# A change to a kernel

A Trainium2 kernel in raw Bass. Each change is traced through the code before it is run; then its result is given, and at the end why.

## The inputs

The reference program's inputs, by name, type and shape:

~~~text
x: float32 [4096, 128]
adj: float32 [4096, 4096]
L0_gnn_kernel: float32 [128, 128]
L0_gnn_bias: float32 [128]
L0_gnn_beta: float32 [4096]
L0_ffn_gamma: float32 [128]
L0_ffn_beta: float32 [128]
L0_ffn_Wr: float32 [128, 8]
L0_ffn_br: float32 [8]
L0_ffn_W1: float32 [8, 128, 256]
L0_ffn_b1: float32 [8, 256]
L0_ffn_W2: float32 [8, 256, 128]
L0_ffn_b2: float32 [8, 128]
L1_gnn_W: float32 [128, 128]
L1_gnn_B: float32 [128]
L1_ffn_Wg: float32 [128, 8]
L1_ffn_bg: float32 [8]
L1_ffn_bias: float32 [8]
L1_ffn_W1: float32 [8, 128, 256]
L1_ffn_b1: float32 [8, 256]
L1_ffn_W2: float32 [8, 256, 128]
L1_ffn_b2: float32 [8, 128]
~~~

## The kernel

This version passes the check below. Parts that the changes do not touch are left out, as marked.

~~~python
import concourse.bass as bass
from concourse import mybir
from contextlib import ExitStack
def gnn_moe_two_layers(nc, x_t, adj_t, kern0, bias0, beta_t, gamma, beta_ln, wr, br, w1a, b1a, w2a, b2a,
                       wm, bm, wg, bg, gate_bias, w1b, b1b, w2b, b2b, out):
    F32, F32R, U32 = mybir.dt.float32, mybir.dt.float32r, mybir.dt.uint32
    ALU, ACT = mybir.AluOpType, mybir.ActivationFunctionType
    P = 128
    N = adj_t.shape[0]
    D = kern0.shape[0]
    E = wr.shape[1]
    H = w1a.shape[1] // E
    HC = H // P
    T = N // P
    BK = 512
    NB = N // BK
    K4 = BK // P
    EPS = 1e-5
    G = 6
    NG = 5
    S1 = 3
    S2 = 5
    assert D == P and T == G * NG + 2 and NB == 8 and HC == 2 and E == 8
    CUTOFF = 1.0
    TINY = 1e-18
    ctx = ExitStack()
    with ctx:
        def sb(name, shape, dt=F32):
            return ctx.enter_context(nc.sbuf_tensor(name, shape, dt))
        def sem(name):
            return ctx.enter_context(nc.semaphore(name))
        TB = N * 4
        ARENA = (nc.sbuf_base + 31) // 32 * 32
        sb("arena", [P, (1 + NG + S2 + 1) * N + 8])
        def at(name, offset, shape, dt=F32):
            return nc.alloc_sbuf_tensor_at(name, shape, dt, offset=offset)
        R_C = ARENA + TB
        R_R = R_C + NG * TB
        R_A = R_R + S2 * TB
        X = at("X", ARENA, [P, N])
        seed = at("seed", R_C + (NG - 1) * TB, [2 * E, E * P])
        C = at("C", R_C, [P, NG * N])
        ring = [at(f"ring{s}", R_R + s * TB, [P, N]) for s in range(1, S2)]
        ring.insert(0, at("ring0", R_A, [P, N]))
        AG = at("AG", R_R, [P, N])
        MSG = at("MSG", R_R, [P, N])
        ring1 = [at("ring1_0", R_R, [P, N]), ring[3], ring[4]]
        colsum = at("colsum", R_A, [P, N])
        BB = BK * 4
        o = R_R + 3 * TB
        NP = 4
# ... lines 52 to 57 left out
        XL = at("XL", o, [P, BK])
        XLe = at("XLe", o + BB, [P, BK])
        YS = at("YS", o + 2 * BB, [P, BK])
        AGS = at("AGS", o + 3 * BB, [P, BK])
# ... lines 62 to 64 left out
        WBY = E * H * 4
        W1h, W1l, W1raw, W2h, W2l, W2raw = [], [], [], [], [], []
        for L, o in ((0, R_R + TB), (1, R_C)):
# ... lines 68 to 72 left out
        ident = sb("ident", [P, P])
        Kw = sb("Kw", [P, D])
        Wm = sb("Wm", [P, D])
        Bm = sb("Bm", [P, D])
        B0 = sb("B0", [P, D])
# ... lines 78 to 85 left out
        b2l = [sb("b2l0", [2 * E, D], F32R), sb("b2l1", [2 * E, D], F32R)]
        btile = sb("btile", [P, T])
        scl = sb("scl", [P, T])
        ones = sb("ones", [P, 1])
        scratch = sb("scratch", [P, 1])
        tiny = sb("tiny", [P, 1])
        minus2 = sb("minus2", [P, 1])
        nhalf = sb("nhalf", [P, 8])
        euler = sb("euler", [P, K4])
        iota8 = sb("iota8", [P, E])
        xs = [sb(f"xs{s}", [P, D]) for s in range(2)]
# ... lines 97 to 101 left out
        mv = sb("mv", [P, T, 2])
        ve = sb("ve", [P, T])
        rs = sb("rs", [P, T])
# ... lines 105 to 116 left out
        bank = ctx.enter_context(nc.psum_tensor("bank", [P, 8, BK], F32))
        HB = [bank[:, 2 * s:2 * s + 2, :] for s in range(2)]
        YB = bank[:, 4, :]
        GB = bank[:, 5, :]
        MP = bank[:, 6, :]
        ME = bank[:, 7, :]
# ... lines 123 to 125 left out
        w_in = [sem("w_in0"), sem("w_in1")]
        loaded1 = [sem(f"loaded1_{s}") for s in range(S1)]
        loaded2 = [sem(f"loaded2_{s}") for s in range(S2)]
        consts = sem("consts")
        smalls = sem("smalls")
        stats_done = sem("stats_done")
        aggr_done = sem("aggr_done")
        var_ready = sem("var_ready")
        rstd_ready = sem("rstd_ready")
# ... lines 135 to 140 left out
        split1 = sem("split1")
        split2 = sem("split2")
        tile_ready = sem("tile_ready")
        summed = sem("summed")
        prod1 = sem("prod1")
        c_masked = sem("c_masked")
        c_log = sem("c_log")
        c_inverse = sem("c_inverse")
        c_square = sem("c_square")
        c_ready = sem("c_ready")
        biased = sem("biased")
        evac_a = [sem("evac_a0"), sem("evac_a1")]
        evac_v = [sem("evac_v0"), sem("evac_v1")]
        sums_ready = sem("sums_ready")
        scl_ready = sem("scl_ready")
        staged = sem("staged")
        mp_ready = sem("mp_ready")
# ... lines 158 to 182 left out
        def tile(t):
            return bass.ds(t * P, P)
        def blk(b):
            return bass.ds(b * BK, BK)
        M_PRE, M_END = 4, (3, 1)
        N_FIRST = 4
        ROUTE = 10
        def mp_no(L, b, k):
            return b * M_PRE + (L * NB * M_PRE + k)
        def me_no(L, b, k):
            return b * M_END[L] + (L * NB * M_END[0] + k)
        def n_no(L, b):
            return b + L * NB
        def expert_no(L, b, e):
            return b * E + (L * NB * E + e)
# ... lines 198 to 203 left out
        def ahead_of(b, e, par, steps):
            if e + steps < E:
                return b, e + steps, par
            return None if last(b) else (b + 1, e + steps - E, 1 - par)
        def first(b):
            return isinstance(b, int) and b == 0
        def last(b):
            return isinstance(b, int) and b == NB - 1
        params = [(Kw[:, :], kern0), (Wm[:, :], wm), (Bm[:, :], bm.partition_broadcast(P)),
                  (B0[:, :], bias0.partition_broadcast(P)), (Wrt[0][:, :], wr), (Wrt[1][:, :], wg),
                  (brt[0][:, :], br.partition_broadcast(P)), (brt[1][:, :], bg.partition_broadcast(P)),
                  (gb_bc[:, :], gate_bias.partition_broadcast(P)), (gam[:, :], gamma), (bet[:, :], beta_ln),
                  (b1t[0][:, :], b1a), (b1t[1][:, :], b1b)]
        for L, b2 in ((0, b2a), (1, b2b)):
            params += [(b2r[L][0:E, :], b2), (b2r[L][E:2 * E, :], b2)]
        PARAMS = len(params)
        block = ctx.enter_context(nc.Block())
        @block.sync
        def _(sp):
            def load_x(c):
                sp.dma_start(X[:, c * 8 * P:(c + 1) * 8 * P], x_t[:, c * 8 * P:(c + 1) * 8 * P]).then_inc(x_in[c], 16)
            def load1(t, s):
                sp.wait_ge(prod1, t + 1)
                sp.wait_ge(summed, t + 1)
                sp.dma_start(ring1[s][:, :], adj_t[tile(t), :]).then_inc(loaded1[s], 16)
            load_x(0)
            load1(0, 0)
            for c in range(1, 4):
                load_x(c)
            sp.dma_start(W1raw[0][:, :], w1a).then_inc(w_in[0], 16)
            sp.dma_start(W2raw[0][:, :], w2a).then_inc(w_in[0], 16)
            with sp.Fori(0, NG) as g:
                for k in range(G):
                    load1(g * G + (1 + k), (1 + k) % S1)
            load1(T - 1, (T - 1) % S1)
            def load2(t, s):
                sp.dma_start(ring[s][:, :], adj_t[tile(t), :]).then_inc(loaded2[s], 16)
            sp.wait_ge(w2_done, NP + E * NB)
            load2(2, 0)
            load2(3, 1)
            load2(4, 2)
            load2(5, 3)
            sp.wait_ge(me_free, NB * M_END[0])
            load2(6, 4)
            with sp.Fori(1, NG) as g:
                for k in range(1, G):
                    sp.wait_ge(prod2, g * G + (k - G + 3))
                    load2(g * G + (1 + k), k - 1)
            sp.dma_start(W1raw[1][:, :], w1b).then_inc(w_in[1], 16)
            sp.dma_start(W2raw[1][:, :], w2b).then_inc(w_in[1], 16)
            for s, t in ((0, 0), (1, T - 1)):
                sp.wait_ge(prod2, (NG - 1) * G + (s + 1) + 3)
                load2(t, s)
            def store(b):
                sp.wait_ge(me_free, me_no(1, b, 0) + 1)
                sp.dma_start(out[:, blk(b)], X[:, blk(b)]).then_inc(stored, 16)
            with sp.Fori(0, NB - 1) as b:
                store(b)
            store(NB - 1)
            sp.wait_ge(stored, 16 * NB)
        @block.gpsimd
        def _(pool):
            pool.memset(ident[:, :], 0.0).then_inc(consts, 1)
            pool.memset(seed[:, :], 0.0).then_inc(consts, 1)
            pool.memset(ones[:, :], 1.0).then_inc(consts, 1)
            pool.memset(tiny[:, :], TINY).then_inc(consts, 1)
            pool.memset(minus2[:, :], -2.0).then_inc(consts, 1)
            pool.memset(nhalf[:, :], -0.5).then_inc(consts, 1)
            pool.memset(euler[:, :], 2.718281828459045).then_inc(consts, 1)
            pool.iota(iota8[:, :], [[1, E]], base=0, channel_multiplier=0,
                      allow_small_or_imprecise_dtypes=True).then_inc(consts, 1)
            pool.wait_ge(consts, 8)
            pool.affine_select(out=ident[:, :], in_=ident[:, :], compare_op=ALU.not_equal, fill=1.0, base=0,
                               pattern=[[-1, P]], channel_multiplier=1).then_inc(consts, 1)
            v = seed[:, :].rearrange("p (e q) -> p e q", q=P)
            for r in range(2):
                if r:
                    pool.wait_ge(consts, 10)
                pool.affine_select(out=v, in_=v, compare_op=ALU.not_equal, fill=1.0, base=-E * r,
                                   pattern=[[-1, E], [0, P]], channel_multiplier=1).then_inc(consts, 1)
            for c in range(N_FIRST):
                pool.wait_ge(var_ready, c + 1)
                pool.tensor_tensor(rs[:, 8 * c:8 * c + 8], ve[:, 8 * c:8 * c + 8], nhalf[:, :],
                                   ALU.pow).then_inc(rstd_ready, 1)
            def split(L, hi, lo, raw, done):
                pool.wait_ge(w_in[L], 32)
                pool.tensor_copy(hi[:, :], raw[:, :]).then_inc(done, 1)
                pool.wait_ge(done, 2 * L + 1)
                pool.tensor_tensor(lo[:, :], raw[:, :], hi[:, :].bitcast(F32), ALU.subtract).then_inc(done, 1)
            split(0, W1h[0], W1l[0], W1raw[0], split1)
            split(0, W2h[0], W2l[0], W2raw[0], split2)
            pool.wait_ge(params_in, PARAMS * 16)
            for c in range(4):
                pool.wait_ge(tile_ready, 8 * c + 8)
                v = X[:, c * 8 * P:(c + 1) * 8 * P].rearrange("p (t d) -> p t d", d=D)
                pool.tensor_tensor(v, v, B0[:, :].unsqueeze(1).to_broadcast([P, 8, D]), ALU.add).then_inc(biased, 1)
            def power(n):
                pool.wait_ge(var_ready, n + (N_FIRST + 1))
                pool.tensor_tensor(rs[:, 0:K4], ve[:, 0:K4], nhalf[:, 0:K4], ALU.pow).then_inc(rstd_ready, 1)
            def stage(L, b):
                pool.tensor_copy(AGS[:, :], AG[:, blk(b)]).then_inc(staged, 1)
            def end(b):
                pool.wait_ge(e_var, b + 1)
# ... lines 307 to 310 left out
            def low_hidden(L, b, e):
                n = expert_no(L, b, e)
                pool.wait_ge(hi_ready, n + 1)
                for c in range(HC):
                    pool.tensor_tensor(hlo[e % NP][:, c, :], hid[e % NP][:, c, :], hhi[e % 2][:, c, :].bitcast(F32),
                                       ALU.subtract).then_inc(lo_ready, 1)
            def experts(L):
                pool.wait_ge(evac_a[L], 1)
                stage(L, 0)
                power(n_no(L, 0))
                gate_exp(L, 0)
                pool.wait_ge(evac_a[L], 4)
                pool.wait_ge(evac_v[L], 4)
                pool.wait_ge(mp_ready, mp_no(L, 0, 0) + 1)
                stage(L, 1)
                for e in range(2):
                    low_hidden(L, 0, e)
                def body(b, par):
                    for e in range(E):
                        if e == 0 and not last(b):
                            power(n_no(L, b + 1))
                        nxt = ahead_of(b, e, par, 2)
                        if nxt:
                            low_hidden(L, *nxt[:2])
                        if e == 2 and not last(b):
                            gate_exp(L, b + 1)
                        if e == 4 and L == 0 and not first(b):
                            end(b - 1)
                        if e == 5 and not last(b) and not (isinstance(b, int) and b == NB - 2):
                            pool.wait_ge(mp_ready, mp_no(L, b + 1, 0) + 1)
                            stage(L, b + 2)
                body(0, 0)
                with pool.Fori(0, (NB - 4) // 2) as g:
                    body(g * 2 + 1, 1)
                    body(g * 2 + 2, 0)
                body(NB - 3, 1)
                body(NB - 2, 0)
                body(NB - 1, 1)
                if L == 0:
                    end(NB - 1)
# ... lines 351 to 363 left out
        def _(dve):
            def settle():
                nc.vector.memset(scratch[:, :], 0.0)
            def norm_stats(n, src, factor, eps):
# ... lines 368 to 377 left out
                nc.vector.tensor_scalar(ve[:, 0:K4], mv[:, 0:K4, 1], factor, eps, ALU.mult, ALU.add).then_inc(var_ready, 1)
            def normalise(n, src):
                dve.wait_ge(rstd_ready, n + (N_FIRST + 1))
                for k in range(K4):
                    ins = nc.vector.tensor_scalar(XL[:, k * P:(k + 1) * P], src(k), mv[:, k, 0:1], rs[:, k:k + 1],
                                                  ALU.subtract, ALU.mult)
                ins.then_inc(normed, 1)
            def end_stats(b):
# ... lines 386 to 394 left out
                dve.wait_ge(e_aggr, b + 1)
                nc.vector.tensor_scalar(vee[:, :], mve[:, :, 1], EPS, None, ALU.add).then_inc(e_var, 1)
            def end_normalise(b):
                dve.wait_ge(e_rstd, b + 1)
# ... lines 399 to 401 left out
                ins.then_inc(e_normed, 1)
            def X_rows(b):
                return lambda k: X[:, tile(b * K4 + k)]
            dve.sem_inc(summed, S1)
            dve.sem_inc(gated, 2)
            def first_stats(c):
                dve.wait_ge(x_in[c], 16)
                for k in range(8):
                    t = 8 * c + k
                    ins = nc.vector.bn_stats(st[:, k, :], X[:, t * P:(t + 1) * P])
                ins.then_inc(stats_done, 1)
                dve.wait_ge(stats_done, c + 1)
                for k in range(8):
                    ins = nc.vector.bn_aggr(mv[:, 8 * c + k, :], st[:, k, :])
                ins.then_inc(aggr_done, 1)
                dve.wait_ge(aggr_done, c + 1)
                nc.vector.tensor_scalar(ve[:, 8 * c:8 * c + 8], mv[:, 8 * c:8 * c + 8, 1], EPS, None,
                                        ALU.add).then_inc(var_ready, 1)
            def small_operands():
                dve.wait_ge(params_in, PARAMS * 16)
                for L in range(2):
                    nc.vector.tensor_copy(b2h[L][:, :], b2r[L][:, :]).then_inc(smalls, 1)
                nc.vector.tensor_tensor(brt[1][:, :], brt[1][:, :], gb_bc[:, :], ALU.add).then_inc(smalls, 1)
                dve.wait_ge(smalls, 3)
                for L in range(2):
                    nc.vector.tensor_tensor(b2l[L][:, :], b2r[L][:, :], b2h[L][:, :].bitcast(F32),
                                            ALU.subtract).then_inc(smalls, 1)
                dve.wait_ge(consts, 11)
                nc.vector.tensor_copy(sel[:, :], seed[:, :]).then_inc(smalls, 1)
            first_stats(0)
            dve.wait_ge(beta_in, 16)
            dve.wait_ge(consts, 9)
            dve.wait_ge(rstd_ready, 1)
            def graph1_tile(t, s, xslot, arrivals, cached=None):
                buf = ring1[s]
                dve.wait_ge(loaded1[s], arrivals * 16)
                if cached is not None:
                    nc.vector.scalar_tensor_tensor(C[:, bass.ds(cached * N, N)], buf[:, :], CUTOFF, buf[:, :],
                                                   ALU.is_lt, ALU.mult).then_inc(c_masked, 1)
                dve.wait_ge(prod1, t + 2)
                nc.vector.tensor_scalar(xs[xslot][:, :], X[:, tile(t)], mv[:, bass.ds(t, 1), 0], rs[:, bass.ds(t, 1)],
                                        ALU.subtract, ALU.mult)
                if cached is not None:
                    dve.wait_ge(c_masked, cached + 1)
                nc.vector.scalar_tensor_tensor(buf[:, tile(t)], ident[:, :], btile[:, bass.ds(t, 1)],
                                               buf[:, tile(t)], ALU.mult, ALU.add).then_inc(tile_ready, 1)
                dve.wait_ge(tile_ready, t + 1)
                if first(t):
                    nc.vector.tensor_copy(colsum[:, :], buf[:, :]).then_inc(summed, 1)
                else:
                    dve.wait_ge(summed, t + S1)
                    nc.vector.tensor_tensor(colsum[:, :], colsum[:, :], buf[:, :], ALU.add).then_inc(summed, 1)
            def square_cached(g):
                dve.wait_ge(c_inverse, g + 1)
                v = C[:, bass.ds(g * N, N)]
                nc.vector.scalar_tensor_tensor(v, v, 2.0, v, ALU.subtract, ALU.mult).then_inc(c_square, 1)
            graph1_tile(0, 0, 0, 1)
            first_stats(1)
            def group(g):
                for k in range(G):
                    t = 1 + k
                    graph1_tile(g * G + t, t % S1, t % 2, g * 2 + (t // S1 + 1), g if k == 0 else None)
                    if k == 3:
                        square_cached(g)
                    if first(g) and k in (1, 2):
                        first_stats(1 + k)
                    if first(g) and k == 4:
                        small_operands()
                        dve.wait_ge(rstd_ready, N_FIRST)
            group(0)
            with dve.Fori(1, NG) as g:
                group(g)
            graph1_tile(T - 1, (T - 1) % S1, (T - 1) % 2, (T - 1) // S1 + 1)
            dve.wait_ge(prod1, T + S1)
            for b in range(7, 3, -1):
                nc.vector.tensor_copy(AG[:, b * BK:(b + 1) * BK], bank[:, b, :]).then_inc(evac_v[0], 1)
            dve.wait_ge(sums_ready, 1)
            nc.vector.reciprocal(scl[:, :], ME[:, 0:T]).then_inc(scl_ready, 1)
            dve.wait_ge(scl_ready, 1)
            dve.wait_ge(biased, 4)
            def gate_hidden(L, b, e):
                n = expert_no(L, b, e)
                dve.wait_ge(acted, n * 2 + 6)
                dve.wait_ge(gb_ready, n + 1)
                h = hid[e % NP]
                nc.vector.tensor_tensor(h[:, :, :], h[:, :, :],
                                        GB.unsqueeze(1).to_broadcast([P, HC, BK]), ALU.mult).then_inc(gated, 1)
            def add_graph(L, b):
                u = mp_no(L, b, 0)
# ... lines 491 to 619 left out
            square_streamed(NG * S2 + 1, 1)
            dve.wait_ge(w_in[1], 32)
            nc.vector.tensor_copy(W2h[1][:, :], W2raw[1][:, :]).then_inc(split2, 1)
            dve.wait_ge(split2, 3)
            nc.vector.tensor_tensor(W2l[1][:, :], W2raw[1][:, :], W2h[1][:, :].bitcast(F32),
                                    ALU.subtract).then_inc(split2, 1)
            dve.wait_ge(prod2, T + 2)
            for b in range(7, 3, -1):
                nc.vector.tensor_copy(AG[:, b * BK:(b + 1) * BK], bank[:, b, :]).then_inc(evac_v[1], 1)
            experts(1)
        @block.scalar
        def _(act):
            act.dma_start(btile[:, :], beta_t).then_inc(beta_in, 16)
            for dst, src in params:
                act.dma_start(dst, src).then_inc(params_in, 16)
            act.sem_inc(acted, 4)
            act.preload_act_table_set("natural_log_exp_and_others")
            act.wait_ge(consts, 8)
            for g in range(NG):
                v = C[:, g * N:(g + 1) * N]
                act.wait_ge(c_masked, g + 1)
                nc.scalar.activation(v, v, ACT.Ln, bias=tiny[:, :]).then_inc(c_log, 1)
                act.wait_ge(c_log, g + 1)
                nc.scalar.activation(v, v, ACT.Exp, scale=-1.0).then_inc(c_inverse, 1)
                act.wait_ge(c_square, g + 1)
                nc.scalar.activation(v, v, ACT.Exp, scale=-2.0, bias=minus2[:, :]).then_inc(c_ready, 1)
            act.wait_ge(prod1, T + S1)
            for b in range(4):
                nc.scalar.activation(AG[:, b * BK:(b + 1) * BK], bank[:, b, :], ACT.Copy).then_inc(evac_a[0], 1)
            def hidden(L, b, e):
                n = expert_no(L, b, e)
                act.wait_ge(w2_done, n + 1)
                for c in range(HC):
                    act.wait_ge(hid_ready, n * 2 + (c + 1))
                    nc.scalar.activation(hid[e % NP][:, c, :], HB[e % 2][:, c, :], ACT.Gelu if L == 0 else ACT.Relu,
                                         bias=b1t[L][:, e * HC + c:e * HC + c + 1]).then_inc(acted, 1)
            def high_hidden(L, b, e):
                n = expert_no(L, b, e)
                act.wait_ge(gated, n + 3)
                act.wait_ge(w2_done, n + 3)
                nc.scalar.activation(hhi[e % 2][:, :, :], hid[e % NP][:, :, :], ACT.Copy).then_inc(hi_ready, 1)
            def transposed_rows(L, b, par):
                u = mp_no(L, b, 1)
                act.wait_ge(mp_ready, u + 1)
                if L == 0:
                    nc.scalar.activation(xT[:, :], MP, ACT.Identity, scale=gam[:, :], bias=bet[:, :]).then_inc(mp_free, 1)
                else:
                    nc.scalar.activation(xT[:, :], MP, ACT.Copy).then_inc(mp_free, 1)
                act.wait_ge(mp_free, u + 1)
                nc.scalar.activation(XTh[par][:, :], xT[:, :], ACT.Copy).then_inc(xh_ready, 1)
            def transposed_gates(L, b, par):
                act.wait_ge(mp_ready, mp_no(L, b, 3) + 1)
                nc.scalar.activation(wT[par][:, :], MP[0:2 * E, :], ACT.Copy).then_inc(mp_free, 1)
            def message_rows(b):
# ... lines 674 to 681 left out
            def experts(L):
                transposed_rows(L, 0, 0)
                transposed_gates(L, 0, 0)
                hidden(L, 0, 0)
                hidden(L, 0, 1)
                high_hidden(L, 0, 0)
                hidden(L, 0, 2)
                high_hidden(L, 0, 1)
                def body(b, par):
                    ahead, behind = not last(b), not first(b)
                    for e in range(E):
                        nxt = ahead_of(b, e, par, 3)
                        if nxt:
                            hidden(L, *nxt[:2])
                        nxt = ahead_of(b, e, par, 2)
                        if nxt:
                            high_hidden(L, *nxt[:2])
                        if e == 1 and ahead:
                            transposed_rows(L, b + 1, 1 - par)
                        if e == 4 and ahead:
                            transposed_gates(L, b + 1, 1 - par)
                        if e == 6 and behind and L == 0:
                            message_rows(b - 1)
                    act.wait_ge(w2_done, expert_no(L, b, E - 1) + (NP + 1))
                    nc.scalar.activation(YS[:, :], YB, ACT.Copy).then_inc(y_out, 1)
                blocks(act, body)
                if L == 0:
                    act.preload_act_table_set("natural_log_exp_and_others")
                    invert_first(0, 0)
                    message_rows(NB - 1)
                    invert_second(0, 0)
            experts(0)
            def sensitivity(u, s):
                act.wait_ge(square, u + 1)
                nc.scalar.activation(ring[s][:, :], ring[s][:, :], ACT.Exp, scale=-2.0,
                                     bias=minus2[:, :]).then_inc(f_ready, 1)
            def stream(g):
                for s in range(S2):
# ... lines 720 to 731 left out
            sensitivity(NG * S2 + 1, 1)
            act.wait_ge(prod2, T + 2)
            for b in range(4):
                nc.scalar.activation(AG[:, b * BK:(b + 1) * BK], bank[:, b, :], ACT.Copy).then_inc(evac_a[1], 1)
            experts(1)
        @block.tensor
        def _(pe):
            pe.sem_inc(prod1, S1)
            pe.sem_inc(w2_done, NP)
            pe.sem_inc(prod2, 2)
            def product(xslot, adj, start, stop):
                for b in range(NB):
                    ins = nc.tensor.matmul(bank[:, b, :], xs[xslot][:, :], adj[:, b * BK:(b + 1) * BK],
                                           start=start, stop=stop)
                return ins
            def graph1(t, s, xslot, start=False, stop=False):
                pe.wait_ge(tile_ready, t + 1)
                product(xslot, ring1[s], start, stop).then_inc(prod1, 1)
            graph1(0, 0, 0, start=True)
            with pe.Fori(0, NG) as g:
                for k in range(G):
                    t = 1 + k
                    graph1(g * G + t, t % S1, t % 2)
            graph1(T - 1, (T - 1) % S1, (T - 1) % 2, stop=True)
            pe.wait_ge(summed, T + S1)
            pe.wait_ge(evac_v[0], 1)
            for t in range(T):
                ins = nc.tensor.matmul(ME[:, t:t + 1], colsum[:, t * P:(t + 1) * P], ones[:, :], start=True, stop=True)
            ins.then_inc(sums_ready, 1)
            def graph_rows(L, b):
                pe.wait_ge(staged, b + (NB * L + 1))
                if not (first(b) and L == 0):
                    pe.wait_ge(mp_free, mp_no(L, b, 0))
                for k in range(K4):
                    a = AGS[:, k * P:(k + 1) * P]
                    if L == 0:
                        ins = nc.tensor.matmul(MP[:, k * P:(k + 1) * P], a, Kw[:, :], start=True, stop=True)
                    else:
                        ins = nc.tensor.transpose(MP[:, k * P:(k + 1) * P], a, ident[:, :])
                ins.then_inc(mp_ready, 1)
            def transpose_rows(L, b):
                pe.wait_ge(normed, n_no(L, b) + 1)
                pe.wait_ge(mp_free, mp_no(L, b, 1))
                for k in range(K4):
                    ins = nc.tensor.transpose(MP[:, k * P:(k + 1) * P], XL[:, k * P:(k + 1) * P], ident[:, :])
                ins.then_inc(mp_ready, 1)
            def logits(L, b):
                pe.wait_ge(mp_free, mp_no(L, b, 2))
                for k in range(K4):
                    ins = nc.tensor.matmul(MP[:, k * E:(k + 1) * E], xT[:, k * P:(k + 1) * P], Wrt[L][:, :],
                                           start=True, stop=True)
                ins.then_inc(mp_ready, 1)
# ... lines 784 to 822 left out
            def gate(L, b, e, par):
# ... lines 824 to 826 left out
                nc.tensor.matmul(GB, sel[:, e * P:(e + 1) * P], wT[par][:, :], start=True,
                                 stop=True).then_inc(gb_ready, 1)
            def output_bias(L, b, par):
                if not (first(b) and L == 0):
# ... lines 831 to 845 left out
                ins.then_inc(w2_done, 1)
            def experts(L):
                pe.wait_ge(evac_v[L], 2)
                graph_rows(L, 0)
                transpose_rows(L, 0)
                logits(L, 0)
                pe.wait_ge(evac_a[L], 4)
                pe.wait_ge(evac_v[L], 4)
                pe.wait_ge(split1, 2 * L + 2)
                up(L, 0, 0, 0)
                transpose_gates(L, 0)
# ... lines 857 to 859 left out
                gate(L, 0, 1, 0)
                pe.wait_ge(split2, 2 * L + 2)
                def body(b, par):
                    ahead, behind = not last(b), not first(b)
# ... lines 864 to 906 left out
            def group(g, start=False):
                graph2_cached(g, start)
                for s in range(S2):
                    graph2_streamed(g * G + (1 + s), g * S2 + s, s)
# ... lines 911 to 918 left out
def kernel(x, adj, L0_gnn_kernel, L0_gnn_bias, L0_gnn_beta, L0_ffn_gamma, L0_ffn_beta, L0_ffn_Wr, L0_ffn_br,
# ... lines 920 to 925 left out
    N, D = np.shape(x)
    P = 128
    def rows(a):
        return np.asarray(a).reshape(N // P, P, D).transpose(1, 0, 2).reshape(P, -1)
    def up(w):
        return np.asarray(w).transpose(1, 0, 2).reshape(D, -1)
    def chunks(w):
        w = np.asarray(w)
        return w.reshape(w.shape[0], w.shape[1] // P, P, -1).transpose(2, 0, 1, 3).reshape(P, -1)
    ins = {
        "x_t": rows(x), "adj_t": np.asarray(adj).T, "kern0": L0_gnn_kernel, "bias0": L0_gnn_bias,
        "beta_t": np.asarray(L0_gnn_beta).reshape(N // P, P).T,
        "gamma": np.asarray(L0_ffn_gamma).reshape(D, 1), "beta_ln": np.asarray(L0_ffn_beta).reshape(D, 1),
        "wr": L0_ffn_Wr, "br": L0_ffn_br, "w1a": up(L0_ffn_W1), "b1a": chunks(L0_ffn_b1),
        "w2a": chunks(L0_ffn_W2), "b2a": L0_ffn_b2, "wm": L1_gnn_W, "bm": L1_gnn_B,
# ... lines 941 to 945 left out
    for name, a in ins.items():
        a = np.ascontiguousarray(a)
        arrays[f"in_{name}"] = a
        args.append(nc.dram_tensor(f"in_{name}", a.shape, mb.dt.from_np(a.dtype), kind="ExternalInput").ap())
    args.append(nc.dram_tensor("out_x", (P, N), mb.dt.float32, kind="ExternalOutput").ap())
# ... lines 951 to 955 left out
~~~

## The check

Each version is built for the chip and then run in the instruction-level simulator with its race detector on. The run must end, and the outputs must be finite and agree with the reference within bounds. A version can fail by a data race, a semaphore race, a deadlock, NaN or inf, wrong values, a read of memory that it has not written, or a refusal by the build. The simulator fills memory that was never written with NaN and refuses most reads of bytes that still belong to an earlier tile. The race detector takes semaphore waits and drains, with what follows from them, as order. Queue order serves between TensorE's matmuls and transposes, except in the row-tile case below; on another engine it does not order a compute instruction's write after an earlier compute instruction's read, whatever the distance. It also counts as data races, when nothing orders them, two engines on one PSUM bank and 32-partition quadrant, reads included; two matmuls from different row tiles of one tiling mode into one bank and quadrant; and two Pool instructions in which different Q7 cores both read or both write the same 16 partitions, the cores being counted from each operand's start partition. A wait on an engine's compute instruction covers its earlier compute instructions. Most reads of SBUF or PSUM bytes last written under another tensor's name are refused, padding included.

## Change 1, to the kernel above

~~~diff
--- before.py
+++ after.py
@@ -20,6 +20,8 @@
     NG = 5
     S1 = 3
     S2 = 5
+    NF = 3
+    Q = N // 4
     assert D == P and T == G * NG + 2 and NB == 8 and HC == 2 and E == 8
     CUTOFF = 1.0
     TINY = 1e-18
@@ -38,14 +40,23 @@
         R_R = R_C + NG * TB
         R_A = R_R + S2 * TB
         X = at("X", ARENA, [P, N])
-        seed = at("seed", R_C + (NG - 1) * TB, [2 * E, E * P])
+        o = R_A + TB // 8 * 5
+        seed = at("seed", o, [2 * E, E * P])
+        o += E * P * 4
+        saved = at("saved", o, [P, P])
+        xsh = [at(f"xsh{s}", o + (1 + s) * P * 4, [P, D], F32R) for s in range(2)]
+        xsl = [at("xsl0", o + 3 * P * 4, [P, D], F32R), sb("xsl1", [P, D], F32R)]
+        sums = at("sums", R_R + 4 * TB + 2 * BK * 4, [T, P])
+        Klast = at("Klast", R_C + (NG - 1) * TB, [P, D])
         C = at("C", R_C, [P, NG * N])
         ring = [at(f"ring{s}", R_R + s * TB, [P, N]) for s in range(1, S2)]
         ring.insert(0, at("ring0", R_A, [P, N]))
         AG = at("AG", R_R, [P, N])
         MSG = at("MSG", R_R, [P, N])
         ring1 = [at("ring1_0", R_R, [P, N]), ring[3], ring[4]]
-        colsum = at("colsum", R_A, [P, N])
+        lo1 = [at(f"lo1_{s}", R_R + k * TB, [P, N], F32R) for s, k in enumerate((0, 3, 4))]
+        hi1 = at("hi1", R_A, [P, (NB - NF) * BK], F32R)
+        PARTS = ((NF, NF + 2), (NF + 2, NB))
         BB = BK * 4
         o = R_R + 3 * TB
         NP = 4
@@ -86,8 +97,8 @@
         b2l = [sb("b2l0", [2 * E, D], F32R), sb("b2l1", [2 * E, D], F32R)]
         btile = sb("btile", [P, T])
         scl = sb("scl", [P, T])
-        ones = sb("ones", [P, 1])
         scratch = sb("scratch", [P, 1])
+        scratch_a = sb("scratch_a", [P, 1])
         tiny = sb("tiny", [P, 1])
         minus2 = sb("minus2", [P, 1])
         nhalf = sb("nhalf", [P, 8])
@@ -127,6 +138,7 @@
         loaded1 = [sem(f"loaded1_{s}") for s in range(S1)]
         loaded2 = [sem(f"loaded2_{s}") for s in range(S2)]
         consts = sem("consts")
+        kw_ready = sem("kw_ready")
         smalls = sem("smalls")
         stats_done = sem("stats_done")
         aggr_done = sem("aggr_done")
@@ -141,8 +153,16 @@
         split1 = sem("split1")
         split2 = sem("split2")
         tile_ready = sem("tile_ready")
-        summed = sem("summed")
+        xs_f = sem("xs_f")
+        xs_h = sem("xs_h")
+        xs_ready = sem("xs_ready")
+        hi1_ready = sem("hi1_ready")
+        lo1_ready = sem("lo1_ready")
+        prod_a = sem("prod_a")
         prod1 = sem("prod1")
+        loaded_c = sem("loaded_c")
+        c_saved = sem("c_saved")
+        c_restored = sem("c_restored")
         c_masked = sem("c_masked")
         c_log = sem("c_log")
         c_inverse = sem("c_inverse")
@@ -151,6 +171,7 @@
         biased = sem("biased")
         evac_a = [sem("evac_a0"), sem("evac_a1")]
         evac_v = [sem("evac_v0"), sem("evac_v1")]
+        sums_in = sem("sums_in")
         sums_ready = sem("sums_ready")
         scl_ready = sem("scl_ready")
         staged = sem("staged")
@@ -209,7 +230,9 @@
             return isinstance(b, int) and b == 0
         def last(b):
             return isinstance(b, int) and b == NB - 1
-        params = [(Kw[:, :], kern0), (Wm[:, :], wm), (Bm[:, :], bm.partition_broadcast(P)),
+        def arrival1(g, k):
+            return (None, g * 2 + 1, g * 2 + 2, g + 1, g * 2 + 2, g * 2 + 3)[k]
+        params = [(Kw[:, :], kern0), (Klast[:, :], kern0[D - 1:D, :].partition_broadcast(P)), (Wm[:, :], wm), (Bm[:, :], bm.partition_broadcast(P)),
                   (B0[:, :], bias0.partition_broadcast(P)), (Wrt[0][:, :], wr), (Wrt[1][:, :], wg),
                   (brt[0][:, :], br.partition_broadcast(P)), (brt[1][:, :], bg.partition_broadcast(P)),
                   (gb_bc[:, :], gate_bias.partition_broadcast(P)), (gam[:, :], gamma), (bet[:, :], beta_ln),
@@ -224,18 +247,26 @@
                 sp.dma_start(X[:, c * 8 * P:(c + 1) * 8 * P], x_t[:, c * 8 * P:(c + 1) * 8 * P]).then_inc(x_in[c], 16)
             def load1(t, s):
                 sp.wait_ge(prod1, t + 1)
-                sp.wait_ge(summed, t + 1)
                 sp.dma_start(ring1[s][:, :], adj_t[tile(t), :]).then_inc(loaded1[s], 16)
             load_x(0)
             load1(0, 0)
             for c in range(1, 4):
                 load_x(c)
-            sp.dma_start(W1raw[0][:, :], w1a).then_inc(w_in[0], 16)
-            sp.dma_start(W2raw[0][:, :], w2a).then_inc(w_in[0], 16)
-            with sp.Fori(0, NG) as g:
-                for k in range(G):
+            def group_loads1(g):
+                sp.dma_start(C[:, bass.ds(g * N, N)], adj_t[tile(g * G + 1), :]).then_inc(loaded_c, 16)
+                for k in range(1, G):
                     load1(g * G + (1 + k), (1 + k) % S1)
+                    if first(g) and k == 2:
+                        sp.dma_start(W1raw[0][:, :], w1a).then_inc(w_in[0], 16)
+                        sp.dma_start(W2raw[0][:, :], w2a).then_inc(w_in[0], 16)
+            group_loads1(0)
+            with sp.Fori(1, NG) as g:
+                sp.wait_ge(prod1, g * G + (1 + 1))
+                group_loads1(g)
             load1(T - 1, (T - 1) % S1)
+            sp.wait_ge(evac_a[0], 4)
+            sp.wait_ge(evac_v[0], 4)
+            sp.dma_start(sums[:, :].unsqueeze(0), AG[D - 1:D, :].rearrange("o (t p) -> o t p", p=P)).then_inc(sums_in, 16)
             def load2(t, s):
                 sp.dma_start(ring[s][:, :], adj_t[tile(t), :]).then_inc(loaded2[s], 16)
             sp.wait_ge(w2_done, NP + E * NB)
@@ -265,23 +296,24 @@
         def _(pool):
             pool.memset(ident[:, :], 0.0).then_inc(consts, 1)
             pool.memset(seed[:, :], 0.0).then_inc(consts, 1)
-            pool.memset(ones[:, :], 1.0).then_inc(consts, 1)
+            for s in range(2):
+                pool.memset(xs[s][:, D - 1:D], 1.0).then_inc(consts, 1)
             pool.memset(tiny[:, :], TINY).then_inc(consts, 1)
             pool.memset(minus2[:, :], -2.0).then_inc(consts, 1)
             pool.memset(nhalf[:, :], -0.5).then_inc(consts, 1)
             pool.memset(euler[:, :], 2.718281828459045).then_inc(consts, 1)
             pool.iota(iota8[:, :], [[1, E]], base=0, channel_multiplier=0,
                       allow_small_or_imprecise_dtypes=True).then_inc(consts, 1)
-            pool.wait_ge(consts, 8)
+            pool.wait_ge(consts, 9)
             pool.affine_select(out=ident[:, :], in_=ident[:, :], compare_op=ALU.not_equal, fill=1.0, base=0,
                                pattern=[[-1, P]], channel_multiplier=1).then_inc(consts, 1)
             v = seed[:, :].rearrange("p (e q) -> p e q", q=P)
             for r in range(2):
                 if r:
-                    pool.wait_ge(consts, 10)
+                    pool.wait_ge(consts, 11)
                 pool.affine_select(out=v, in_=v, compare_op=ALU.not_equal, fill=1.0, base=-E * r,
                                    pattern=[[-1, E], [0, P]], channel_multiplier=1).then_inc(consts, 1)
-            for c in range(N_FIRST):
+            def first_powers(c):
                 pool.wait_ge(var_ready, c + 1)
                 pool.tensor_tensor(rs[:, 8 * c:8 * c + 8], ve[:, 8 * c:8 * c + 8], nhalf[:, :],
                                    ALU.pow).then_inc(rstd_ready, 1)
@@ -290,13 +322,29 @@
                 pool.tensor_copy(hi[:, :], raw[:, :]).then_inc(done, 1)
                 pool.wait_ge(done, 2 * L + 1)
                 pool.tensor_tensor(lo[:, :], raw[:, :], hi[:, :].bitcast(F32), ALU.subtract).then_inc(done, 1)
-            split(0, W1h[0], W1l[0], W1raw[0], split1)
-            split(0, W2h[0], W2l[0], W2raw[0], split2)
+            def stationary(t, s):
+                pool.wait_ge(xs_f, t + 1)
+                pool.wait_ge(prod1, t + 2)
+                pool.tensor_copy(xsh[s][:, :], xs[s][:, :]).then_inc(xs_h, 1)
+                pool.wait_ge(xs_h, t + 1)
+                pool.tensor_tensor(xsl[s][:, :], xs[s][:, :], xsh[s][:, :].bitcast(F32), ALU.subtract).then_inc(xs_ready, 1)
+                pool.tensor_tensor(X[:, tile(t)], X[:, tile(t)], B0[:, :], ALU.add).then_inc(biased, 1)
+            first_powers(0)
             pool.wait_ge(params_in, PARAMS * 16)
-            for c in range(4):
-                pool.wait_ge(tile_ready, 8 * c + 8)
-                v = X[:, c * 8 * P:(c + 1) * 8 * P].rearrange("p (t d) -> p t d", d=D)
-                pool.tensor_tensor(v, v, B0[:, :].unsqueeze(1).to_broadcast([P, 8, D]), ALU.add).then_inc(biased, 1)
+            stationary(0, 0)
+            first_powers(1)
+            for k in range(G):
+                stationary(1 + k, (1 + k) % 2)
+                if k in (1, 2):
+                    first_powers(1 + k)
+                if k == 4:
+                    split(0, W1h[0], W1l[0], W1raw[0], split1)
+                if k == 5:
+                    split(0, W2h[0], W2l[0], W2raw[0], split2)
+            with pool.Fori(1, NG) as g:
+                for k in range(G):
+                    stationary(g * G + (1 + k), (1 + k) % 2)
+            stationary(T - 1, (T - 1) % 2)
             def power(n):
                 pool.wait_ge(var_ready, n + (N_FIRST + 1))
                 pool.tensor_tensor(rs[:, 0:K4], ve[:, 0:K4], nhalf[:, 0:K4], ALU.pow).then_inc(rstd_ready, 1)
@@ -402,7 +450,6 @@
                 ins.then_inc(e_normed, 1)
             def X_rows(b):
                 return lambda k: X[:, tile(b * K4 + k)]
-            dve.sem_inc(summed, S1)
             dve.sem_inc(gated, 2)
             def first_stats(c):
                 dve.wait_ge(x_in[c], 16)
@@ -421,64 +468,90 @@
                 dve.wait_ge(params_in, PARAMS * 16)
                 for L in range(2):
                     nc.vector.tensor_copy(b2h[L][:, :], b2r[L][:, :]).then_inc(smalls, 1)
+                nc.vector.tensor_tensor(Kw[:, :], Kw[:, :], Klast[:, :], ALU.subtract).then_inc(kw_ready, 1)
                 nc.vector.tensor_tensor(brt[1][:, :], brt[1][:, :], gb_bc[:, :], ALU.add).then_inc(smalls, 1)
                 dve.wait_ge(smalls, 3)
                 for L in range(2):
                     nc.vector.tensor_tensor(b2l[L][:, :], b2r[L][:, :], b2h[L][:, :].bitcast(F32),
                                             ALU.subtract).then_inc(smalls, 1)
-                dve.wait_ge(consts, 11)
+                dve.wait_ge(consts, 12)
                 nc.vector.tensor_copy(sel[:, :], seed[:, :]).then_inc(smalls, 1)
             first_stats(0)
             dve.wait_ge(beta_in, 16)
-            dve.wait_ge(consts, 9)
+            dve.wait_ge(consts, 10)
             dve.wait_ge(rstd_ready, 1)
-            def graph1_tile(t, s, xslot, arrivals, cached=None):
-                buf = ring1[s]
-                dve.wait_ge(loaded1[s], arrivals * 16)
+            def prepare(t, s, xslot, arrivals, cached=None):
+                if cached is None:
+                    dve.wait_ge(loaded1[s], arrivals * 16)
+                    block = ring1[s][:, tile(t)]
+                else:
+                    dve.wait_ge(loaded_c, cached * 16 + 16)
+                    block = C[:, bass.ds(cached * N + t * P, P)]
+                    nc.vector.tensor_copy(saved[:, :], block).then_inc(c_saved, 1)
+                dve.wait_ge(prod1, t + 2)
+                nc.vector.tensor_scalar(xs[xslot][:, 0:D - 1], X[:, bass.ds(t * P, D - 1)], mv[:, bass.ds(t, 1), 0],
+                                        rs[:, bass.ds(t, 1)], ALU.subtract, ALU.mult).then_inc(xs_f, 1)
                 if cached is not None:
-                    nc.vector.scalar_tensor_tensor(C[:, bass.ds(cached * N, N)], buf[:, :], CUTOFF, buf[:, :],
-                                                   ALU.is_lt, ALU.mult).then_inc(c_masked, 1)
-                dve.wait_ge(prod1, t + 2)
-                nc.vector.tensor_scalar(xs[xslot][:, :], X[:, tile(t)], mv[:, bass.ds(t, 1), 0], rs[:, bass.ds(t, 1)],
-                                        ALU.subtract, ALU.mult)
-                if cached is not None:
-                    dve.wait_ge(c_masked, cached + 1)
-                nc.vector.scalar_tensor_tensor(buf[:, tile(t)], ident[:, :], btile[:, bass.ds(t, 1)],
-                                               buf[:, tile(t)], ALU.mult, ALU.add).then_inc(tile_ready, 1)
-                dve.wait_ge(tile_ready, t + 1)
-                if first(t):
-                    nc.vector.tensor_copy(colsum[:, :], buf[:, :]).then_inc(summed, 1)
-                else:
-                    dve.wait_ge(summed, t + S1)
-                    nc.vector.tensor_tensor(colsum[:, :], colsum[:, :], buf[:, :], ALU.add).then_inc(summed, 1)
-            def square_cached(g):
-                dve.wait_ge(c_inverse, g + 1)
-                v = C[:, bass.ds(g * N, N)]
-                nc.vector.scalar_tensor_tensor(v, v, 2.0, v, ALU.subtract, ALU.mult).then_inc(c_square, 1)
-            graph1_tile(0, 0, 0, 1)
+                    dve.wait_ge(c_saved, cached + 1)
+                nc.vector.scalar_tensor_tensor(block, ident[:, :], btile[:, bass.ds(t, 1)],
+                                               block, ALU.mult, ALU.add).then_inc(tile_ready, 1)
+            def low_tile(t, s, part, cached=None):
+                c = slice(PARTS[part][0] * BK, PARTS[part][1] * BK)
+                h = slice(c.start - NF * BK, c.stop - NF * BK)
+                src = ring1[s][:, c] if cached is None else C[:, bass.ds(cached * N + c.start, c.stop - c.start)]
+                dve.wait_ge(hi1_ready, t * 2 + (part + 1))
+                nc.vector.tensor_tensor(lo1[s][:, c], src, hi1[:, h].bitcast(F32), ALU.subtract).then_inc(lo1_ready, 1)
+            def cached_piece(g, k, half):
+                if k == 1 and half == 0:
+                    dve.wait_ge(prod1, g * G + (1 + 1 + S1))
+                    nc.vector.tensor_copy(C[:, bass.ds(g * N + (g * G + 1) * P, P)], saved[:, :]).then_inc(c_restored, 1)
+                    dve.wait_ge(c_restored, g + 1)
+                if k in (1, 2):
+                    v = C[:, bass.ds(g * N + (2 * (k - 1) + half) * Q, Q)]
+                    nc.vector.scalar_tensor_tensor(v, v, CUTOFF, v, ALU.is_lt, ALU.mult).then_inc(c_masked, 1)
+                if k in (4, 5):
+                    if half == 0:
+                        dve.wait_ge(c_inverse, g * 2 + (k - 3))
+                    v = C[:, bass.ds(g * N + (2 * (k - 4) + half) * Q, Q)]
+                    nc.vector.scalar_tensor_tensor(v, v, 2.0, v, ALU.subtract, ALU.mult).then_inc(c_square, 1)
+            prepare(0, 0, 0, 1)
+            low_tile(0, 0, 0)
+            low_tile(0, 0, 1)
             first_stats(1)
+            prepare(1, 1, 1, None, 0)
             def group(g):
                 for k in range(G):
                     t = 1 + k
-                    graph1_tile(g * G + t, t % S1, t % 2, g * 2 + (t // S1 + 1), g if k == 0 else None)
-                    if k == 3:
-                        square_cached(g)
+                    cached = g if k == 0 else None
+                    low_tile(g * G + t, t % S1, 0, cached)
+                    low_tile(g * G + t, t % S1, 1, cached)
+                    cached_piece(g, k, 0)
+                    if first(g) and k == 4:
+                        dve.wait_ge(rstd_ready, N_FIRST)
+                    if k < G - 1:
+                        prepare(g * G + (t + 1), (t + 1) % S1, (t + 1) % 2, arrival1(g, k + 1))
+                    elif isinstance(g, int) and g == NG - 1:
+                        prepare(T - 1, (T - 1) % S1, (T - 1) % 2, NG + 1)
+                    else:
+                        prepare(g * G + (t + 1), (t + 1) % S1, (t + 1) % 2, None, g + 1)
+                    cached_piece(g, k, 1)
                     if first(g) and k in (1, 2):
                         first_stats(1 + k)
-                    if first(g) and k == 4:
+                    if first(g) and k == 3:
                         small_operands()
-                        dve.wait_ge(rstd_ready, N_FIRST)
             group(0)
-            with dve.Fori(1, NG) as g:
+            with dve.Fori(1, NG - 1) as g:
                 group(g)
-            graph1_tile(T - 1, (T - 1) % S1, (T - 1) % 2, (T - 1) // S1 + 1)
+            group(NG - 1)
+            low_tile(T - 1, (T - 1) % S1, 0)
+            low_tile(T - 1, (T - 1) % S1, 1)
             dve.wait_ge(prod1, T + S1)
             for b in range(7, 3, -1):
                 nc.vector.tensor_copy(AG[:, b * BK:(b + 1) * BK], bank[:, b, :]).then_inc(evac_v[0], 1)
             dve.wait_ge(sums_ready, 1)
             nc.vector.reciprocal(scl[:, :], ME[:, 0:T]).then_inc(scl_ready, 1)
             dve.wait_ge(scl_ready, 1)
-            dve.wait_ge(biased, 4)
+            dve.wait_ge(biased, T)
             def gate_hidden(L, b, e):
                 n = expert_no(L, b, e)
                 dve.wait_ge(acted, n * 2 + 6)
@@ -634,15 +707,56 @@
                 act.dma_start(dst, src).then_inc(params_in, 16)
             act.sem_inc(acted, 4)
             act.preload_act_table_set("natural_log_exp_and_others")
-            act.wait_ge(consts, 8)
-            for g in range(NG):
-                v = C[:, g * N:(g + 1) * N]
-                act.wait_ge(c_masked, g + 1)
+            act.wait_ge(consts, 9)
+            def take_wait():
+                nc.scalar.activation(scratch_a[:, :], minus2[:, :], ACT.Copy)
+            def high_tile(t, s, cached=None):
+                act.wait_ge(tile_ready, t + 1)
+                for part, (b0, b1) in enumerate(PARTS):
+                    if part == 0:
+                        act.wait_ge(prod_a, t + 1)
+                    else:
+                        act.wait_ge(prod1, t + S1)
+                    n = (b1 - b0) * BK
+                    if cached is None:
+                        src = ring1[s][:, b0 * BK:b1 * BK]
+                    else:
+                        take_wait()
+                        src = C[:, bass.ds(cached * N + b0 * BK, n)]
+                    nc.scalar.activation(hi1[:, (b0 - NF) * BK:(b1 - NF) * BK], src, ACT.Copy).then_inc(hi1_ready, 1)
+            def cached_log(g, h):
+                act.wait_ge(c_masked, g * 4 + (2 * h + 2))
+                take_wait()
+                v = C[:, bass.ds(g * N + h * 2 * Q, 2 * Q)]
                 nc.scalar.activation(v, v, ACT.Ln, bias=tiny[:, :]).then_inc(c_log, 1)
-                act.wait_ge(c_log, g + 1)
+            def cached_inverse(g, h):
+                act.wait_ge(c_log, g * 2 + (h + 1))
+                take_wait()
+                v = C[:, bass.ds(g * N + h * 2 * Q, 2 * Q)]
                 nc.scalar.activation(v, v, ACT.Exp, scale=-1.0).then_inc(c_inverse, 1)
-                act.wait_ge(c_square, g + 1)
+            def cached_exp(g):
+                act.wait_ge(c_square, g * 4 + 4)
+                take_wait()
+                v = C[:, bass.ds(g * N, N)]
                 nc.scalar.activation(v, v, ACT.Exp, scale=-2.0, bias=minus2[:, :]).then_inc(c_ready, 1)
+            def group(g):
+                for k in range(G):
+                    high_tile(g * G + (1 + k), (1 + k) % S1, g if k == 0 else None)
+                    if k == 0 and not first(g):
+                        cached_exp(g - 1)
+                    if k == 2:
+                        cached_log(g, 0)
+                    if k == 3:
+                        cached_log(g, 1)
+                        cached_inverse(g, 0)
+                    if k == 4:
+                        cached_inverse(g, 1)
+            high_tile(0, 0)
+            group(0)
+            with act.Fori(1, NG) as g:
+                group(g)
+            high_tile(T - 1, (T - 1) % S1)
+            cached_exp(NG - 1)
             act.wait_ge(prod1, T + S1)
             for b in range(4):
                 nc.scalar.activation(AG[:, b * BK:(b + 1) * BK], bank[:, b, :], ACT.Copy).then_inc(evac_a[0], 1)
@@ -737,6 +851,7 @@
         @block.tensor
         def _(pe):
             pe.sem_inc(prod1, S1)
+            pe.sem_inc(prod_a, 1)
             pe.sem_inc(w2_done, NP)
             pe.sem_inc(prod2, 2)
             def product(xslot, adj, start, stop):
@@ -744,20 +859,31 @@
                     ins = nc.tensor.matmul(bank[:, b, :], xs[xslot][:, :], adj[:, b * BK:(b + 1) * BK],
                                            start=start, stop=stop)
                 return ins
-            def graph1(t, s, xslot, start=False, stop=False):
+            def graph1(t, s, x, start=False, stop=False, cached=None):
                 pe.wait_ge(tile_ready, t + 1)
-                product(xslot, ring1[s], start, stop).then_inc(prod1, 1)
+                for b in range(NF):
+                    src = (ring1[s][:, b * BK:(b + 1) * BK] if cached is None
+                           else C[:, bass.ds(cached * N + b * BK, BK)])
+                    nc.tensor.matmul(bank[:, b, :], xs[x][:, :], src, start=start, stop=stop)
+                pe.wait_ge(xs_ready, t + 1)
+                for part, (b0, b1) in enumerate(PARTS):
+                    pe.wait_ge(lo1_ready, t * 2 + (part + 1))
+                    for b in range(b0, b1):
+                        h = hi1[:, (b - NF) * BK:(b - NF + 1) * BK]
+                        nc.tensor.matmul(bank[:, b, :], xsh[x][:, :], h, start=start, stop=False)
+                        nc.tensor.matmul(bank[:, b, :], xsl[x][:, :], h, start=False, stop=False)
+                        ins = nc.tensor.matmul(bank[:, b, :], xsh[x][:, :], lo1[s][:, b * BK:(b + 1) * BK],
+                                               start=False, stop=stop)
+                    ins.then_inc(prod_a if part == 0 else prod1, 1)
             graph1(0, 0, 0, start=True)
             with pe.Fori(0, NG) as g:
                 for k in range(G):
                     t = 1 + k
-                    graph1(g * G + t, t % S1, t % 2)
+                    graph1(g * G + t, t % S1, t % 2, cached=g if k == 0 else None)
             graph1(T - 1, (T - 1) % S1, (T - 1) % 2, stop=True)
-            pe.wait_ge(summed, T + S1)
-            pe.wait_ge(evac_v[0], 1)
-            for t in range(T):
-                ins = nc.tensor.matmul(ME[:, t:t + 1], colsum[:, t * P:(t + 1) * P], ones[:, :], start=True, stop=True)
-            ins.then_inc(sums_ready, 1)
+            def row_sums():
+                pe.wait_ge(sums_in, 16)
+                nc.tensor.transpose(ME[:, 0:T], sums[:, :], ident[0:T, 0:T]).then_inc(sums_ready, 1)
             def graph_rows(L, b):
                 pe.wait_ge(staged, b + (NB * L + 1))
                 if not (first(b) and L == 0):
@@ -846,7 +972,12 @@
                 ins.then_inc(w2_done, 1)
             def experts(L):
                 pe.wait_ge(evac_v[L], 2)
+                if L == 0:
+                    pe.wait_ge(kw_ready, 1)
                 graph_rows(L, 0)
+                if L == 0:
+                    pe.wait_ge(evac_v[0], 4)
+                    row_sums()
                 transpose_rows(L, 0)
                 logits(L, 0)
                 pe.wait_ge(evac_a[L], 4)
~~~

### Trace

1. Diff in order:
 - NF=3, Q=1024. seed moves to R_A+10240; new saved, xsh0/1, xsl0 follow it. sums sits at R_R+4TB+4096, Klast at R_C+4TB.
 - colsum goes; lo1_s overlays ring1_s; hi1 [P,2560] at R_A; PARTS (3,5),(5,8).
 - ones leaves; scratch_a, xsl1 and new semaphores arrive; summed leaves.
 - Klast joins params. SP loads cached tiles straight into C, moves the weight loads, and copies AG row 127 into sums.
 - Pool sets xs column 127 to 1, splits xs, adds B0 per tile.
 - DVE: Kw minus Klast, prepare, low_tile, cached_piece.
 - ACT: high_tile and a spread-out Ln/Exp chain.
 - PE: fp32 on banks 0-2, three fp32r products on banks 3-7, row_sums by transpose.

2. Arena bytes: TB=16384, so `TB // 8 * 5` = 10240, exactly hi1's 2560×4. seed takes 4096 to 14336, saved to 14848, xsh to 15872, xsl0 to 16384. No overlap, and R_A's slot is filled exactly. Outside it, xsl1 adds 512 bytes per partition and scratch_a replaces ones. The full total cannot be formed, since lines are left out.

3. Does the algebra hold? A normalised row sums to zero, so the last feature equals minus the others, and Kw minus its last row gives the same product. Row 127 of Kw becomes exactly 0, so the ones column adds nothing to the rows while bank row 127 holds the adjacency sums. `kw_ready` guards graph_rows. The values are sound up to rounding.

4. consts: ident, seed, two xs, tiny, minus2, nhalf, euler, iota make 9; the ident select makes 10; the seed selects 11 and 12. Waits at 9, 10, 11 and 12 match. PE reads xs column 127 after tile_ready, whose DVE chain passed consts 10.

5. Loads. Slot 0 receives t=0,3,6,9,…; slot 2 receives 2,5,8,…; slot 1 receives 4,10,…,28,31. arrival1 for g=0 gives 1,2,1,2,3 for k=1..5, and for g=4 gives 9,10,5,10,11. The final tile 31 waits for 6 arrivals: five group loads plus its own. load1(t) waits prod1≥t+1; with the initial 3, tiles through t-3 are complete. That closes reuse even though the summed wait is gone, because PE consumes lo1_ready, which follows DVE's and ACT's reads.

6. Is hi1 overwritten early? Tile t part 0 waits `prod_a, t + 1`: initial 1 plus t tiles, so tiles through t-1 are done. Part 1 waits prod1≥t+3, the same set. DVE's hi1 reads precede those PE increments through lo1_ready. At t=0 the waits are 1 and 3, met by the sem_incs; at t=31 they are 32 and 34, met after tile 30.

7. In-place lo1. Part 0 covers columns 1536-2559, part 1 2560-4095; ACT's part 1 read is disjoint from DVE's part 0 write, and PE's fp32 read stops at 1535. hi1_ready lies between ACT's read and DVE's overwrite, and its tile_ready dependency covers the diagonal write. Later reads of these columns use lo1 until a full DMA rewrites ring1. For a cached tile, s=1 and tile t-3 used that buffer; prepare's prod1≥t+2 finishes tiles through t-2.

8. xs and Pool. prepare(t) waits for tiles through t-2, whose PE products followed xs_ready, so Pool's reads of that slot are over. stationary has the same wait before rewriting xsh, and xs_h separates the copy from the subtract. Adding B0 to X follows xs_f, hence follows DVE's normalisation and earlier statistics reads. biased reaches 32 and the wait is T=32.

9. Cached chain: saved is copied, c_saved waited, the block altered; restore waits prod1≥6g+5, meaning tiles 0..6g+1 complete, which includes the cached one. c_restored precedes both the mask and the next saved write. c_masked reaches 4g+2 and 4g+4; c_log 2g+1 and 2g+2; c_inverse 2g+1 and 2g+2; c_square 4g+4. All are met by program placement: ACT's inverse of half 0 comes in k=3 and DVE wants it in k=4.

10. Can the engines lock? For g=0: first_powers(1) needs first_stats(1), which needs low_tile(0), which needs only ACT. first_powers(2) follows stationary(2), while first_stats(2) ends DVE's k=1, needing tiles 0 and 1 only. Weight loads need tile 0 complete, well before split in Pool's k=4. DVE's prepare of the next cached tile, in k=5, needs loaded_c, whose SP wait prod1≥6g+8 means tiles through 6g+4; DVE has already issued lows through 6g+6. cached_exp(g-1) waits for a square issued after that prepare, which needs no later ACT work. Middle g=2 and last g=4 have the same order. No cycle appears.

11. Klast shares slot 4 of C. The C DMA for g=4 waits prod1≥26, tiles through 22; DVE's subtraction was in group 0, so it is ordered. saved, xsh, xsl0, hi1 and seed are dead once prod1 reaches 35, before evacuation starts the layer's later use of R_A. The scratch layout in left-out lines is not guessed at.

12. PSUM: each bank opens with start at t=0 only and closes at t=31; in banks 3-7 only the first of the three products carries start, and the last carries stop. The Trainium skill says a first flag clears the bits of a whole bank and quadrant, and here each bank holds one group. row_sums writes bank 7 after evac_v 4; DVE's reciprocal waits sums_ready.

13. sums DMA: `sums[:, :].unsqueeze(0)` is [1,32,128] with partitions in the second dimension behind a unit one; the source is one AG row after both evacuations. The Trainium skill warns that a DMA side stepping partitions in a non-leading dim mis-addresses, and also that engines are picked by the slowest non-size-1 dim. A leading dim of size 1 carries no step, so if unit dims drop, partitions lead. The printed lines do not decide this. Likewise `kern0[D - 1:D, :].partition_broadcast(P)` may carry a unit dim against [P,D]; the builder's treatment is unseen.

14. Weighing: ordering, counts and values close. The riskiest new access is lo1 written in place over ring1, closed by `dve.wait_ge(hi1_ready, t * 2 + (part + 1))`. The residual doubt is the two DMA shapes of step 13, which no printed line shows to fail. A pass is forecast.

Verdict before the run: it passes the check (chance of passing: 71 in 100).

### Result

The version was refused by the build.

~~~text
ValueError: I-207: neuron-cc cannot compile the DMA traced at kernel.py:269. Its destination access pattern on sums_55 is [[1, 1], [256, 16], [1, 256]] ([step, count] in elements, after Bass reshaped it to match the other side), starting at element 0. Dim 0 has a step of 1, but dim 0 on SB visits partitions, which are 128 elements apart in this tensor. To stay inside one partition, make that partition dim 0 with a count of 1 and put the steps in later dims, for example tile[p : p + 1, :].rearrange("o (a b) -> o a b", b=...). To visit several partitions, step a multiple of 128 elements, or issue one DMA for each step of dim 0.
  line 1083, in kernel: r = run_bass_kernel_spmd(nc, [arrays], core_ids=[0])
~~~

## Trying a fix

Step 13's first doubt is the fault: on `sums_55`, `unsqueeze(0)` leads with [1, 1], and reshaping leaves [256, 16], [1, 256], not rows 128 elements apart. Dim 0 must name the partition; 32 single-row copies do so on both sides, and `sums_in` must count 512.

~~~diff
--- before.py
+++ after.py
@@ -267,5 +267,6 @@
             sp.wait_ge(evac_a[0], 4)
             sp.wait_ge(evac_v[0], 4)
-            sp.dma_start(sums[:, :].unsqueeze(0), AG[D - 1:D, :].rearrange("o (t p) -> o t p", p=P)).then_inc(sums_in, 16)
+            for t in range(T):
+                sp.dma_start(sums[t:t + 1, :], AG[D - 1:D, t * P:(t + 1) * P]).then_inc(sums_in, 16)
             def load2(t, s):
                 sp.dma_start(ring[s][:, :], adj_t[tile(t), :]).then_inc(loaded2[s], 16)
@@ -883,5 +884,5 @@
             graph1(T - 1, (T - 1) % S1, (T - 1) % 2, stop=True)
             def row_sums():
-                pe.wait_ge(sums_in, 16)
+                pe.wait_ge(sums_in, 16 * T)
                 nc.tensor.transpose(ME[:, 0:T], sums[:, :], ident[0:T, 0:T]).then_inc(sums_ready, 1)
             def graph_rows(L, b):
~~~

Each copy takes 128 elements from partition 127 of `AG` to one partition of `sums`, with a real partition in dim 0 on both sides. The transpose waits for all 32 completions, 512 in total, so no partial count can release it. No bytes are added. The remaining risk is a second fault that the refusal hid, such as a clash of `sums` with scratch placed in left-out lines; a pass is likelier. Chance of passing: 77 in 100.

The patched version failed with a data race.

~~~text
RaceCondition: Single-core race (core 0)
WRITE(scratch_a) without proper synchronization with prior op WRITE(scratch_a) which is Activation instruction #22, but this WRITE is only synchronized with Activation instructions through #21.
Prior Instruction I-3186 : ACT Activation wait:S[prod_a]>=2 out=[dt.float32@scratch_a_set:[[1, 128], [1, 1]]] in=[dt.float32@minus2_set:[[1, 128], [1, 1]], 0, 1, 0] func=ActivationFunctionType.Copy 
Current Instruction I-3189 : ACT Activation wait:S[prod1]>=4 out=[dt.float32@scratch_a_set:[[1, 128], [1, 1]]] in=[dt.float32@minus2_set:[[1, 128], [1, 1]], 0, 1, 0] func=ActivationFunctionType.Copy 
~~~

### A second try, on top of the first

The first fault is gone: the build accepts the copies, and a race it hid now shows. The prior line, I-3186, is `take_wait` for tile 1, part 0 (`prod_a` >= 2); the current line, I-3189, is the part 1 call (`prod1` >= 4). Both write the one column of `scratch_a`. Count 4 less the initial 3 proves only tile 0 complete, so Activation is known through #21, while the prior write is #22. Change 1's `take_wait` set this off; the log, inverse and exp calls share the column. Each call site in a group needs its own column: two parts, one exp, two logs and two inverses make seven. A site's next use comes a group later, after `high_tile` waits whose product and lows follow a later Activation instruction than the old write.

~~~diff
--- before.py
+++ after.py
@@ -99,5 +99,5 @@
         scl = sb("scl", [P, T])
         scratch = sb("scratch", [P, 1])
-        scratch_a = sb("scratch_a", [P, 1])
+        scratch_a = sb("scratch_a", [P, 7])
         tiny = sb("tiny", [P, 1])
         minus2 = sb("minus2", [P, 1])
@@ -710,6 +710,6 @@
             act.preload_act_table_set("natural_log_exp_and_others")
             act.wait_ge(consts, 9)
-            def take_wait():
-                nc.scalar.activation(scratch_a[:, :], minus2[:, :], ACT.Copy)
+            def take_wait(i):
+                nc.scalar.activation(scratch_a[:, i:i + 1], minus2[:, :], ACT.Copy)
             def high_tile(t, s, cached=None):
                 act.wait_ge(tile_ready, t + 1)
@@ -723,20 +723,20 @@
                         src = ring1[s][:, b0 * BK:b1 * BK]
                     else:
-                        take_wait()
+                        take_wait(part)
                         src = C[:, bass.ds(cached * N + b0 * BK, n)]
                     nc.scalar.activation(hi1[:, (b0 - NF) * BK:(b1 - NF) * BK], src, ACT.Copy).then_inc(hi1_ready, 1)
             def cached_log(g, h):
                 act.wait_ge(c_masked, g * 4 + (2 * h + 2))
-                take_wait()
+                take_wait(3 + h)
                 v = C[:, bass.ds(g * N + h * 2 * Q, 2 * Q)]
                 nc.scalar.activation(v, v, ACT.Ln, bias=tiny[:, :]).then_inc(c_log, 1)
             def cached_inverse(g, h):
                 act.wait_ge(c_log, g * 2 + (h + 1))
-                take_wait()
+                take_wait(5 + h)
                 v = C[:, bass.ds(g * N + h * 2 * Q, 2 * Q)]
                 nc.scalar.activation(v, v, ACT.Exp, scale=-1.0).then_inc(c_inverse, 1)
             def cached_exp(g):
                 act.wait_ge(c_square, g * 4 + 4)
-                take_wait()
+                take_wait(2)
                 v = C[:, bass.ds(g * N, N)]
                 nc.scalar.activation(v, v, ACT.Exp, scale=-2.0, bias=minus2[:, :]).then_inc(c_ready, 1)
~~~

No column is written twice within a group, and between groups the tile waits order the old write before the new one, the last `cached_exp` included. The waits and their counts stay as they were, so no new lock can arise. `scratch_a` grows by 24 bytes per partition, a small risk to a space total that cannot be formed. The larger risk is a further fault later in the run, since the race stopped it at tile 1. Chance of passing: 74 in 100.

The patched version passed the check.

The run confirms the `sums` copies and the seven columns together; it was not run on a chip. The patch cures both faults for the check, giving up the single DMA for 32 and 24 bytes per partition. "Each call site in a group needs its own column" overstates: by k=2 the `high_tile` waits cover the writes at k=0, so the logs could reuse those columns, and a completion wait would serve too.

## Why change 1 failed

The Trainium skill's page on DMA gives the deciding rule: on the SBUF side of a DMA the partition comes from dim 0 alone, and later steps stay inside that partition's row. Before the change no such DMA existed; matmuls over `colsum` with `ones` gave the row sums.

The second fault rests on the check's order: queue order does not make one Activation write safe after another to the same bytes without a wait or a drain that covers the first. Every `take_wait` copies the same column of `minus2` and nothing printed reads `scratch_a`, so no printed value depended on the order of these writes, and the seven columns answer the check alone. Before the change, the printed Activation block had no such filler write.

On a chip. The build refuses this version, so no program exists and nothing reaches a chip.

The trace in hindsight. Step 13 went wrong. It quoted the right line and the right warning, then wrote "A leading dim of size 1 carries no step, so if unit dims drop, partitions lead" and "The printed lines do not decide this". The dropping of the unit dim was assumed: `.unsqueeze(0)` puts a dim before the partitions of `sums`, which is the case the cited rule warns of. The rule about the slowest non-size-1 dim concerns the number of engines, not which dim gives the partition. Step 14 then wrote of two DMA shapes "which no printed line shows to fail", which is false of the `sums` line.

The second doubt in step 13, `kern0[D - 1:D, :].partition_broadcast(P)`, was unfounded for the check: the patched version keeps that line and passed.

Step 14 also wrote "ordering, counts and values close", which the race disproves. Step 1 names `scratch_a` and step 2 counts its space, but no step traces the writes of `take_wait` to it; step 6 follows the same waits for `hi1` only.

Step 2's 10240, hi1's 2560×4, is right, as are the semaphore counts of steps 4 and 6.

To carry over. When a DMA gets a new access pattern in SBUF, as source or destination, check that the partitions are dim 0 of that pattern as written; a unit dim put in front by `unsqueeze(0)` takes that place. Trace scratch outputs too: in this check a value that nothing reads can still race when an engine other than TensorE writes it twice without a wait or a drain that covers the first write.
